# A change to a kernel

A Trainium2 kernel in raw Bass. Each change is traced through the code before it is run; then its result is given, and at the end why.

## The inputs

From the reference program:

~~~python
kernel_name = 'mk_cond_seq_d4_seqx_r4_e9a80c'
~~~

The reference program's inputs, by name, type and shape:

~~~text
x: float32 [4, 512, 288]
cond_1152: float32 [4, 288]
L0_cond_w_adaln: float32 [288, 1728]
L0_cond_b_adaln: float32 [1728]
L0_cond_w_qkv: float32 [288, 864]
L0_cond_b_qkv: float32 [864]
L0_cond_w_proj: float32 [288, 288]
L0_cond_b_proj: float32 [288]
L0_cond_w_gate: float32 [288, 4]
L0_cond_w1: float32 [4, 288, 1152]
L0_cond_b1: float32 [4, 1152]
L0_cond_w2: float32 [4, 1152, 288]
L0_cond_b2: float32 [4, 288]
L1_cond_W_qkv: float32 [288, 864]
L1_cond_b_qkv: float32 [864]
L1_cond_W_proj: float32 [288, 288]
L1_cond_b_proj: float32 [288]
L1_cond_W_fc1: float32 [288, 1152]
L1_cond_b_fc1: float32 [1152]
L1_cond_W_fc2: float32 [1152, 288]
L1_cond_b_fc2: float32 [288]
L1_cond_W_ada: float32 [288, 1728]
L1_cond_b_ada: float32 [1728]
L2_cond_P: float32 [288, 64]
L2_cond_W: float32 [2016, 288]
L2_cond_b: float32 [2016]
L3_cond_ln1_w: float32 [288]
L3_cond_ln1_b: float32 [288]
L3_cond_wq: float32 [288, 288]
L3_cond_wk: float32 [288, 288]
L3_cond_wv: float32 [288, 288]
L3_cond_wo: float32 [288, 288]
L3_cond_wo_b: float32 [288]
L3_cond_ln2_w: float32 [288]
L3_cond_ln2_b: float32 [288]
L3_cond_fc1_w: float32 [288, 1152]
L3_cond_fc1_b: float32 [1152]
L3_cond_fc2_w: float32 [1152, 288]
L3_cond_fc2_b: float32 [288]
L3_cond_ada_w: float32 [288, 1728]
L3_cond_ada_b: float32 [1728]
~~~

## The kernel

This version passes the check below. Parts that the changes do not touch are left out, as marked.

~~~python
from contextlib import ExitStack
import numpy as np
import concourse.bass as bass
from concourse import mybir
ALU = mybir.AluOpType
ACT = mybir.ActivationFunctionType
AX = mybir.AxisListType
F32 = mybir.dt.float32
F32R = mybir.dt.float32r
I32 = mybir.dt.int32
B, N, C = 4, 512, 288
NH = 16
HD = C // NH
HID = 4 * C
NE = 4
RD = 64
P = 128
TT = N // P
KC = 3
CW = C // KC
REP = 4
CR = C - 2 * P
NJ = HID // P
NQ = 3
NJP = NJ // NQ
AHEAD = 3
HG = 4
NG = NH // HG
HT = P // HD
QT = -(-2 * NH // HT)
QR = [HD * min(HT, 2 * NH - HT * i) for i in range(QT)]
NU = TT * HG
# ... lines 33 to 44 left out
FWD_AT = B * NG * len(FWD_KT)
assert FWD_AT + NE * B * len(FWD_J) == RD and B * NG * TT == RD
RSQRT_MAGIC = 0x5F3759DF
def other_work(g, kt, place, prev, nxt, l):
# ... lines 49 to 64 left out
    for kind, arg in work.get((kt, place), []):
        if kind == "P" and g and not nxt:
            continue
        if kind == "R" and g + arg >= NG and not nxt:
            continue
        if kind in ("on", "rb", "ob") and g == 0 and not prev:
            continue
        if kind[:3] in ("T1", "LN1") and not nxt:
            continue
        if kind[:3] in ("pj", "T2", "LN2", "lg", "lt", "top") and not prev:
# ... lines 75 to 83 left out
        for kt in range(TT):
# ... lines 85 to 90 left out
def banks_of_other_work():
    table = {}
    n = 0
    for g in range(NG):
        for kt in range(TT):
            for place in "ABC":
                for kind, arg in other_work(g, kt, place, True, True, 0):
                    if kind[:2] in ("LN", "to", "rb", "HH"):
# ... lines 99 to 101 left out
                for l in range(2):
                    for kind, arg in other_work(g, kt, place, True, True, l):
                        if kind == "HH":
                            table["HH%d" % l, arg] = 6 + (n - 1) % 2
# ... lines 106 to 111 stand in the diff
    eng.wait_ge(sem, value)
    eng.sem_inc(passed, 1)
def kernel_body(nc, a, out):
    modd = nc.dram_tensor("mod_rows", [NL, B, MOD], F32).ap()
    qkd = nc.dram_tensor("qk_rows", [2 * NH, 2, HD, N], F32).ap()
    vd = nc.dram_tensor("skew_rows", [B, RD * RD], F32).ap()
    with ExitStack() as ctx:
        base = [nc.sbuf_base + 31 & ~31]
        def put(name, shape, dt, at):
            size = 4 * int(np.prod(shape[1:]))
            assert at + size <= nc.sbuf_usable_end, (name, at + size)
            return nc.alloc_sbuf_tensor_at(name, shape, dt, offset=at), at + (size + 31 & ~31)
        def keep(name, shape, dt=F32):
            t, base[0] = put(name, shape, dt, base[0])
# ... lines 126 to 128 left out
        h2T = keep("h2T", [P, KC, B * N])
        wqh = keep("wqh", [P, 2, 3 * C], F32R)
        wqraw, _ = put("wqraw", [P, KC, 3 * C], F32, base[0])
# ... lines 132 to 139 left out
        onesr = keep("onesr", [2, CR], F32R)
# ... lines 141 to 143 left out
        lgT, _ = put("lgT", [NE, N], F32, base[0])
        xn = keep("xn", [P, TT, KC * P])
        hTh = keep("hTh", [P, KC, N], F32R)
        wqt, _ = put("wqt", [P, 3 * C], F32R, base[0])
        hTraw, _ = put("hTraw", [P, KC, N], F32, base[0])
        hTl = keep("hTl", [P, KC, N], F32R)
# ... lines 150 to 152 left out
        qk = keep("qk", [P, 2, 2, N], F32R)
        vaug = keep("vaug", [P, TT, NH, 32])
        mx = keep("mx", [P, NG, TT, HG])
        nm = keep("nm", [P, NG, TT, 2 * HG], F32R)
        oc = keep("oc", [P, N])
# ... lines 158 to 160 left out
        nmT = keep("nmT", [2 * HG, N], F32R)
# ... lines 162 to 171 left out
        hC = keep("hC", [CW, RD])
        hS = keep("hS", [CW, RD])
        hs = keep("hs", [CW, 8])
        hmask = keep("hmask", [CW, RD])
# ... lines 176 to 201 stand in the diff
        EUt, at = put("EUt", [RD, B, C], F32, at)
        zT, zat = put("zT", [RD, N], F32, region)
        xT, _ = put("xT", [CW, KC, N], F32, zat)
# ... lines 205 to 211 stand in the diff
        skew, at = put("skew", [RD, B, RD], F32, at)
        sx, at = put("sx", [RD, 2, B, RD], F32, at)
        ey, at = put("ey", [RD, 2, 2, B, RD], F32, at)
        eye8, at = put("eye8", [RD, 2, B, RD], F32, at)
        assert at <= nc.sbuf_usable_end
        ps = ctx.enter_context(nc.psum_tensor("ps", [P, 8, N], F32))
        def bank(i):
            return ps[:, i, :]
        names = """ld_const ld_x ld_cond ld_wf0 ld_wf1 ld_ada0 ld_ada1 ld_skew ld_gate ld_w ld_p silu_done
            skew_mm skew_out skew_stored0 skew_stored1 sk_tr sk_dve ex_mm ex_ev mod_mm mod_cp mod_rep mod_stored mod_tr md_step
            ln1_step ln2_step xn1_ready xn2_ready xc1_ready xc2_ready tr1_done tr2_done h1_ready h2_ready
            h1r_done h1h_done wq_hi wq_ready qk_mm hi_done lo_done qk_st stack_ld0 stack_ld1 stack_ld2 stack_ld3 ones_ld
            v_mm v_ready max_mm mx_done nh_done nm_ready nm_tr nmT_ready nm_ld0 nm_ld1 st_mm exp_done pv_done
            oc_done on_mm rec_done rbc_ready ob_tr oT_ready pj_mm xa_g xa_done
            lg_mm lg_cp lg_tr tk_step tk_in tk_exp tk_r cw_ready
            ld_wp0 ld_wp1 ld_wp2 ld_b2 hi_w w1_ready w2_ready hh_done hs_done
            fc1_mm gf_done gh_done gl_done fc2_mm evac_done gm_done xm_done
            hh_init hh_step hh_ready hh_mm hh_cp hh_up u_tr u_cp eu_mm eu_cp xc_done xt_tr xt_cp z_mm z_cp r_mm xr_done
            out_done setup_done sp_passed pool_passed dve_passed pe_passed""".split()
        S = {n: ctx.enter_context(nc.semaphore(n)) for n in names}
        block = ctx.enter_context(nc.Block())
        @block.sync
        def _(sp):
            for dst, src in ((ident[:, :], a["ident"]), (cols[:, :, :], a["cols"]),
                             (lowmask[:, :, :, :], a["lowmask"]),
                             (wgate[:, :, :], a["w_gate"].rearrange("c p e -> p c e")), (masks[:, :], a["masks"]),
                             (onesr[:, :].bitcast(F32), a["ones"]), (selden[:, :], a["selden"]), (eye8[:, :, :, :], a["eye8"])):
                sp.dma_start(dst, src).then_inc(S["ld_const"], 16)
            sp.dma_start(silu[0:CW, :, :], a["condT"].rearrange("(c p) b -> p c b", p=CW)).then_inc(S["ld_cond"], 16)
            def load_wf(k):
                src = a["w_skew"][:, k * 1024:(k + 1) * 1024]
                sp.dma_start(wf[0:CW, k % 2, 0:2, :], src[0:2 * CW].rearrange("(c p) n -> p c n", p=CW)).then_inc(S[f"ld_wf{k % 2}"], 16)
                sp.dma_start(wf[:, k % 2, 2, :], src[2 * CW:C + 1]).then_inc(S[f"ld_wf{k % 2}"], 16)
            def load_ada(l):
                src = a["w_ada"][l]
                sp.dma_start(ada[0:CW, l % 2, 0:2, :], src[0:2 * CW].rearrange("(c p) n -> p c n", p=CW)).then_inc(S[f"ld_ada{l % 2}"], 16)
                sp.dma_start(ada[:, l % 2, 2, :], src[2 * CW:C + 1]).then_inc(S[f"ld_ada{l % 2}"], 16)
# ... lines 249 to 265 left out
            for l in range(NL):
# ... lines 267 to 269 left out
                if l == 0:
                    sp.wait_ge(S["mod_mm"], 4 * NL)
                else:
                    sp.wait_ge(S["fc2_mm"], NJ * B * (NE + l - 1) + 3)
# ... lines 274 to 310 stand in the diff
                        stack(b + (B * l + (g > 0)), (g + 3) % NG)
                        if g != 1:
                            maxima(b * NG + (G0 + g + 1), (g + 1) % NG)
                for g in range(NG - 1):
# ... lines 315 to 317 left out
                def load_piece(p, k):
                    sp.dma_start(w1raw[:, :, NJP * P * k:NJP * P * (k + 1)],
                                 a["w1"][p][:, :, NJP * P * k:NJP * P * (k + 1)].rearrange("c p n -> p c n")).then_inc(S[f"ld_wp{k}"], 16)
                    sp.dma_start(w2raw[:, NJP * k:NJP * (k + 1), :],
                                 a["w2"][p][NJP * P * k:NJP * P * (k + 1)].rearrange("(j p) n -> p j n", p=P)).then_inc(S[f"ld_wp{k}"], 16)
                def load_bias(p):
                    sp.dma_start(b2b[:, p % 2, :], a["b2"][p].partition_broadcast(P)).then_inc(S["ld_b2"], 16)
                p = 0 if l == 0 else NE + l - 1
                sp.wait_ge(S["st_mm"], NU * (NG * B * (l + 1) - 1))
# ... lines 327 to 334 left out
                for p in range(1, NE if l == 0 else 0):
                    for k in range(NQ):
                        sp.wait_ge(S["fc1_mm"], NJ * (B * p - 1) + NJP * (k + 1))
                        sp.wait_ge(S["fc2_mm"], NJ * (B * p - 1) + NJP * (k + 1) + 3)
# ... lines 339 to 342 left out
            with sp.Fori(0, B) as b:
# ... lines 344 to 348 left out
        def _(pool):
# ... lines 350 to 379 left out
            for j in range(RD):
# ... lines 381 to 392 left out
                if j + 1 < RD:
                    row, rest = hr[:, j + 1:RD], hA[:, :, j + 1:RD]
# ... lines 395 to 409 left out
        def _(pe):
            mm, tr = nc.tensor.matmul, nc.tensor.transpose
            pe.sem_inc(S["tr2_done"], 2 * KC)
            pe.sem_inc(S["pv_done"], 16)
            pe.sem_inc(S["fc2_mm"], 3)
            pe.wait_ge(S["silu_done"], 2)
            for n in range(8):
# ... lines 417 to 420 left out
                for c in range(KC):
                    k = CW + (c == KC - 1)
                    ins = mm(ps[0:B, n % 4, :], silu[0:k, c, :], wf[0:k, (n // 2) % 2, c, (n % 2) * 512:(n % 2) * 512 + 512],
# ... lines 424 to 427 left out
            for l in range(NL):
# ... lines 429 to 431 left out
                for n in range(4):
                    for c in range(KC):
                        k = CW + (c == KC - 1)
                        ins = mm(ps[0:B, 4 + n, 0:MC], silu[0:k, c, :], ada[0:k, l % 2, c, n * MC:(n + 1) * MC],
# ... lines 436 to 452 left out
            def pair_products(to, left, right):
                for h in range(2):
                    for b in range(B):
                        q = (h * B + b) * RD
                        ins = mm(ps[0:RD, to, q:q + RD], left[:, 1 - h, b, :], right[:, h, b, :], start=True, stop=True)
# ... lines 458 to 463 left out
                e = (TAYLOR - 1 + n) % 2
                pair_products(2 + e, ey[:, e], ey[:, e])
            def products(c, wh, wl, h_high, h_low):
# ... lines 467 to 475 stand in the diff
                        pe.wait_ge(S[reads[n][0]], reads[n][1])
                    reads[n] = (sem, value)
                    return n
                def qk_tile(i, tile):
                    n = bank_free("P", tile, "lo_done", i * QT + (tile + 1))
                    rows, o = QR[tile], HT * HD * tile
                    for c in range(KC):
                        if tile == 0:
                            pe.wait_ge(S["h1_ready"], i * KC + (c + 1))
                        for k, (w, h) in enumerate(products(c, wqh, wql, hTh, hTl)):
                            ins = mm(ps[0:rows, n, :], w[:, c, o:o + rows], h[:, c, :], start=(c == 0 and k == 0), stop=(c == KC - 1))
                    ins.then_inc(S["qk_mm"], 1)
                def v_tile(t):
                    n = bank_free("V", t, "v_ready", it * TT + (t + 1))
                    for c in range(KC):
                        for k, (w, h) in enumerate(products(c, wqh, wql, hTh, hTl)):
                            ins = mm(ps[:, n, 0:C], h[:, c, t * P:(t + 1) * P], w[:, c, 2 * C:3 * C], start=(c == 0 and k == 0), stop=(c == KC - 1))
                    ins.then_inc(S["v_mm"], 1)
                def turn_maxima(g):
                    n = bank_free("R", g % NG, "nmT_ready", G + (g + 1))
                    pe.wait_ge(S["nm_ready"], G + (g + 1))
                    for qt in range(TT):
                        ins = tr(ps[0:2 * HG, n, qt * P:(qt + 1) * P], nm[:, g % NG, qt, :].bitcast(F32), ident[:, :])
                    ins.then_inc(S["nm_tr"], 1)
                def row_sums(g):
                    n = bank_free("on", g % NG, "rec_done", G + (g + 1))
                    pe.wait_ge(S["oc_done"], G + (g + 2))
                    for qt in range(TT):
                        ins = mm(ps[:, n, qt * HG:(qt + 1) * HG], oc[:, qt * P:(qt + 1) * P], selden[:, :], start=True, stop=True)
                    ins.then_inc(S["on_mm"], 1)
                def turn_reciprocals(g):
                    n = bank_free("ob", g % NG, "oT_ready", G + (g + 2))
                    pe.wait_ge(S["rbc_ready"], G + (g + 1))
                    for qt in range(TT):
                        ins = tr(ps[:, n, qt * P:(qt + 1) * P], rbc[:, qt, :, :].rearrange("p h r -> p (h r)"), ident[:, :])
                    ins.then_inc(S["ob_tr"], 1)
                def turn_layernorm(which, c, i):
                    ready, done, read = (("xn1_ready", "tr1_done", "h1r_done"), ("xn2_ready", "tr2_done", "h2_ready"))[which - 1]
# ... lines 514 to 520 left out
                    ins.then_inc(S[done], 1)
                def projection(t, i):
# ... lines 523 to 525 left out
                    for g in range(NG):
                        ins = mm(ps[:, n, 0:C], oT[:, g, t * P:(t + 1) * P], wproj[:, g, :], start=(g == 0), stop=(g == NG - 1))
                    ins.then_inc(S["pj_mm"], 1)
                def gate_logits(i, bb):
                    n = bank_free("lg", 0, "lg_cp", i + 1)
                    pe.wait_ge(S["h2_ready"], i * KC + KC)
                    for c in range(KC):
                        ins = mm(ps[0:NE, n, :], wgate[:, c, :], h2T[:, c, bass.ds(bb * N, N)], start=(c == 0), stop=(c == KC - 1))
# ... lines 534 to 540 left out
                def reflect(s):
                    done = b * (FWD_AT // B) + s if l == 0 else b * (RD // B) + (RD + s)
                    n = bank_free(f"HH{l}", s, "hh_cp", done + 1)
                    wait_alone(pe, S["hh_ready"], done + 1, S["pe_passed"])
# ... lines 545 to 567 stand in the diff
                    if kt == 0:
                        pe.wait_ge(S["oc_done"], G + (g + 1))
                    if g == 0:
                        pe.wait_ge(S["v_ready"], it * TT + (kt + 1))
                    for i in range(HG):
                        ins = mm(ps[32 * i:32 * i + 32, 4, :], vaug[:, kt, g % NG * HG + i, :], pT[:, kt % 2 * HG + i, :],
                                 start=(kt == 0), stop=(kt == TT - 1), tile_position=(0, 32 * i))
                    ins.then_inc(S["pv_done"], 1)
                def tiles(g, kt, which):
                    for i in which:
                        score_tiles(g, kt, (i,))
                        if g + 2 < NG or nxt:
                            max_tiles(g + 2, kt, (i,), 2 * NU)
                def others(g, kt, place):
                    for kind, arg in other_work(g, kt, place, prev, nxt, l):
# ... lines 583 to 604 left out
                def pv(g, kt):
                    if kt:
                        value_products(g, kt - 1)
                    elif g or prev:
                        value_products(g - 1, TT - 1)
                def all_read():
                    for sem, value in reads.values():
                        pe.wait_ge(S[sem], value)
                def start():
# ... lines 614 to 621 left out
                    pe.wait_ge(S["wq_ready"], l + 1)
                    for tile in range(QT - 1):
# ... lines 624 to 626 left out
                    for g in range(2):
                        for qt in range(TT):
                            max_tiles(g, qt, range(HG), 0)
                            if l == 0 and TT * g + qt < DOUBLINGS - KC - QT + 1:
                                double(KC + QT - 1 + TT * g + qt)
                    turn_maxima(0)
# ... lines 633 to 639 stand in the diff
                    turn_reciprocals(NG - 1)
                    for t in range(TT):
                        projection(t, it)
                    p = 0 if l == 0 else NE + l - 1
# ... lines 644 to 650 left out
                    all_read()
                return start, steps, end
            def fc1(p, first, it, j):
                if first and j % NJP == 0:
                    pe.wait_ge(S["w1_ready"], NQ * p + j // NJP + 1)
                pe.wait_ge(S["gh_done"], it * NJ + (j + 1))
                o = j * P
                for c in range(KC):
                    if j == 0:
                        pe.wait_ge(S["hs_done"], it * KC + (c + 1))
                    for n, (w, h) in enumerate(products(c, w1h, w1l, hh, hl)):
                        ins = mm(bank(j % 3), w[:, c, o:o + P], h[:, c, :], start=(c == 0 and n == 0), stop=(c == KC - 1))
                ins.then_inc(S["fc1_mm"], 1)
            def fc2(p, first, it, j):
                if first and j % NJP == 0:
                    pe.wait_ge(S["w2_ready"], NQ * p + j // NJP + 1)
                pe.wait_ge(S["gl_done"], it * NJ + (j + 4))
                for t in range(TT):
                    if j == 0:
                        pe.wait_ge(S["evac_done"], it * TT + (t + 1))
                    for n, (g, w) in enumerate(((gh, w2h), (gh, w2l), (gl, w2h))):
                        ins = mm(ps[:, 4 + t, 0:C], g[:, j % 3, t * P:(t + 1) * P], w[:, j, :], start=(j == 0 and n == 0),
                                 stop=(j == NJ - 1 and n == 2))
                ins.then_inc(S["fc2_mm"], 1)
            def mlp(p, b, first, prev, done, moe):
                it = b + B * p
                for j in range(NJ):
                    if j >= done:
                        fc1(p, first, it, j)
                    if j == 1 and prev:
                        fc2(p - first, False, it - 1, NJ - 1)
                    if j >= 2:
                        fc2(p, first, it, j - 2)
# ... lines 684 to 687 left out
                fc2(p, first, it, NJ - 2)
            def rotation_matrices():
# ... lines 690 to 694 left out
                for b in range(B):
                    ins = mm(ps[0:RD, 4 + b, 0:C], GE[:, b, :], hU[:, :], start=True, stop=True)
                ins.then_inc(S["eu_mm"], 1)
                pe.wait_ge(S["eu_cp"], 1)
            def rotation():
                pe.wait_ge(S["evac_done"], TT * B * (NE + 1) + TT)
                for b in range(B):
# ... lines 702 to 711 left out
                    for c in range(KC):
                        pe.wait_ge(S["xt_cp"], b * KC + (c + 1))
                        ins = mm(ps[0:RD, 3, :], U[:, c, :], xT[:, c, :], start=(c == 0), stop=(c == KC - 1))
                    ins.then_inc(S["z_mm"], 1)
                    pe.wait_ge(S["z_cp"], b + 1)
                    for t in range(TT):
                        if b:
                            pe.wait_ge(S["xr_done"], (b - 1) * TT + t + 1)
                        ins = mm(ps[:, 4 + t, 0:C], zT[:, t * P:(t + 1) * P], EUt[:, b, :], start=True, stop=True)
                        ins.then_inc(S["r_mm"], 1)
            for l in range(NL):
# ... lines 723 to 734 stand in the diff
                    p = e if l == 0 else NE + l - 1
                    mlp(p, 0, True, e > 0, 0 if e else AHEAD, l == 0)
                    with pe.Fori(1, B) as b:
                        mlp(p, b, False, True, 0, l == 0)
                fc2(p, False, B * p + B - 1, NJ - 1)
        @block.scalar
        def _(act):
# ... lines 742 to 755 left out
            def qkv_weights_high(l):
                act.wait_ge(S["ld_w"], 48 * (l + 1))
                A(wqh[:, :, :], wqraw[:, 0:2, :], ACT.Copy).then_inc(S["wq_hi"], 1)
                A(wqt[:, :], wqraw[:, 2, :], ACT.Copy).then_inc(S["wq_hi"], 1)
            for l in range(NL):
# ... lines 761 to 769 left out
                A(modx[:, :, :].rearrange("b s (r c) -> b s r c", c=CR), modsb[:, :].rearrange("b (s c) -> b s c", c=C)[:, :, 2 * P:C].unsqueeze(2)
                  .to_broadcast([B, 6, REP, CR]), ACT.Copy).then_inc(S["mod_rep"], 1)
                act.dma_start(modd[l], modsb[:, :]).then_inc(S["mod_stored"], 16)
            def hidden_tile(l, e, it, j):
                act.wait_ge(S["fc1_mm"], it * NJ + (j + 1))
                act.wait_ge(S["gl_done"], it * NJ + (j + 1))
                act.wait_ge(S["fc2_mm"], it * NJ + (j + 1))
                gelu, bias = ACT.Gelu if l == 2 else ACT.Gelu_apprx_tanh, cols[:, l, COL_FC + NJ * e + j:COL_FC + NJ * e + j + 1]
                A(gf[:, j % 3, :], bank(j % 3), gelu, bias=bias).then_inc(S["gf_done"], 1)
                A(gh[:, j % 3, :], bank(j % 3), gelu, bias=bias).then_inc(S["gh_done"], 1)
            def products_out(n, done, cols=2 * RD):
                act.wait_ge(S["hh_mm"], done + 1)
                A(hR[:, 0:cols], ps[0:CW, n, 0:cols], ACT.Copy).then_inc(S["hh_cp"], 1)
            def weights_high(p, k):
                act.wait_ge(S[f"ld_wp{k}"], 32 * (p + 1))
                o = slice(NJP * P * k, NJP * P * (k + 1))
                if NQ * p + k:
                    act.wait_ge(S["w1_ready"], NQ * p + k)
                A(w1h[:, :, o], w1raw[:, 0:2, o], ACT.Copy).then_inc(S["hi_w"], 1)
                A(w1t[:, :], w1raw[:, 2, o], ACT.Copy).then_inc(S["hi_w"], 1)
                A(w2h[:, NJP * k:NJP * (k + 1), :], w2raw[:, NJP * k:NJP * (k + 1), :], ACT.Copy).then_inc(S["hi_w"], 1)
            def attention_work(l, b, prev, nxt):
                G, it = b * NG + B * NG * l, b + B * l
                def high_part(i, tile):
                    act.wait_ge(S["qk_mm"], i * QT + (tile + 1))
                    if not (isinstance(i, int) and i == 0 and tile < 2):
                        act.wait_ge(S["qk_st"], i * 32 * QT + 32 * max(0, tile - 1))
                    rows = QR[tile]
                    A(qk[0:rows, tile % 2, 0, :], ps[0:rows, BANK["P", tile], :], ACT.Identity, bias=cols[0:rows, l, tile:tile + 1]).then_inc(S["hi_done"], 1)
# ... lines 799 to 805 stand in the diff
                    if which == 1:
                        act.wait_ge(S["v_mm"], i * TT) if not (isinstance(i, int) and i == 0) else None
                        dst = hTraw[:, c, :]
                    else:
                        dst = h2T[:, c, bass.ds(bb * N, N)]
                    A(dst, ps[:, BANK[f"T{which}", c], :], ACT.Identity, bias=modcol[:, l, 2 * which - 2, c, bass.ds(bb, 1)],
                      scale=modcol[:, l, 2 * which - 1, c, bass.ds(bb, 1)]).then_inc(S[("h1r_done", "h2_ready")[which - 1]], 1)
                def split_high(c, i):
                    act.wait_ge(S["h1r_done"], i * KC + (c + 1))
                    A(hTh[:, c, :], hTraw[:, c, :], ACT.Copy).then_inc(S["h1h_done"], 1)
                def spread_reciprocals(g):
                    act.wait_ge(S["rec_done"], G + (g + 1))
                    A(rbc[:, :, :, :], rsm[:, :, :].unsqueeze(3).to_broadcast([P, TT, HG, 32]), ACT.Copy).then_inc(S["rbc_ready"], 1)
                def sums_out(g):
                    act.wait_ge(S["pv_done"], G * TT + (TT * (g + 1) + 16))
                    act.wait_ge(S["oT_ready"], G + (g + 1))
                    A(oc[:, :], bank(4), ACT.Copy).then_inc(S["oc_done"], 1)
                def exps(g, kt, which):
                    if not nxt and g == NG - 1 and kt == TT - 1 and which[0] == 0:
                        weights_high(0 if l == 0 else NE + l - 1, 0)
                    for i in which:
                        act.wait_ge(S["st_mm"], G * NU + (NU * g + kt * HG + i + 1))
                        act.wait_ge(S["pv_done"], G * TT + (TT * g + kt + 15))
                        A(pT[:, kt % 2 * HG + i, :], bank(2 + i % 2), ACT.Exp, scale=SCALE).then_inc(S["exp_done"], 1)
# ... lines 830 to 835 left out
                def reflect_out(s):
                    done = b * (FWD_AT // B) + s if l == 0 else b * (RD // B) + (RD + s)
                    products_out(BANK[f"HH{l}", s], done, (2 - l) * RD)
                def others(g, kt, place):
                    for kind, arg in other_work(g, kt, place, prev, nxt, l):
# ... lines 841 to 857 left out
                def pv(g, kt):
                    if kt == 0 and (g or prev):
                        sums_out(g - 1)
                def start():
# ... lines 862 to 864 left out
                    for tile in range(QT - 1):
# ... lines 866 to 880 left out
            def mlp(l, e, p, b, first, last, done=0):
                it = b + B * p
                for j in range(NJ):
                    for k in weights_at(j, first, last):
                        weights_high(p + (k == 0), k)
                    if j >= done:
# ... lines 887 to 889 left out
            for l in range(NL):
# ... lines 891 to 900 left out
                        A(zT[:, :], ps[0:RD, 3, :], ACT.Copy).then_inc(S["z_cp"], 1)
                act.wait_ge(S["md_step"], 18 * (l + 1))
                act.wait_ge(S["wq_ready"], l + 1)
                attention_work(l, 0, False, True)[0]()
# ... lines 905 to 911 stand in the diff
                if l == 1:
                    act.wait_ge(S["u_tr"], 1)
                    A(hU[:, :], ps[0:RD, 3, 0:C], ACT.Copy).then_inc(S["u_cp"], 1)
                    act.wait_ge(S["eu_mm"], 1)
                    A(EUt[:, :, :], ps[0:RD, 4:8, 0:C], ACT.Copy).then_inc(S["eu_cp"], 1)
                passes = NE if l == 0 else 1
                for e in range(passes):
                    p = e if l == 0 else NE + l - 1
                    mlp(l, e, p, 0, True, False, 0 if e else AHEAD)
                    with act.Fori(1, B - 1) as b:
# ... lines 922 to 926 left out
        def _(dve):
# ... lines 928 to 934 left out
            def layernorm(which, i, b, eps, parts, xn_free=None):
# ... lines 936 to 943 left out
                for part in parts:
                    if part in "ab":
                        for t in (0, 1) if part == "a" else (2, 3):
                            step(V.bn_stats(stats[:, t, :], xrow(b, t)), t == TT - 1)
                    if part == "c":
# ... lines 949 to 953 left out
                    if part in "def":
# ... lines 955 to 957 left out
                    if part == "g":
                        assert k[0] == LN_STEPS, k
                        if xn_free:
                            dve.wait_ge(*xn_free)
                    if part in "gh":
                        for t in (0, 1) if part == "g" else (2, 3):
                            V.tensor_scalar(xn[:, t, 0:C], xrow(b, t), mv[:, t, 0:1], y[:, t:t + 1],
                                            ALU.subtract, ALU.mult).then_inc(S[f"xn{which}_ready"], 1)
                    if part == "h":
                        dve.wait_ge(S[f"xn{which}_ready"], i * TT + TT)
                        V.tensor_copy(xn[:, :, C:KC * P].rearrange("p t (r c) -> p t r c", c=CR),
                                      xn[:, :, 2 * P:C].unsqueeze(2).to_broadcast([P, TT, REP - 1, CR])).then_inc(S[f"xc{which}_ready"], 1)
# ... lines 970 to 986 left out
            def qkv_weights_low(l):
                dve.wait_ge(S["wq_hi"], 2 * (l + 1))
                V.tensor_tensor(wql[:, 0:2, :], wqraw[:, 0:2, :], wqh[:, :, :].bitcast(F32), ALU.subtract)
                V.scalar_tensor_tensor(out=wql[:, 2, :], in0=wqt[:, :].bitcast(F32), scalar=masks[:, 1:2], in1=wqraw[:, 2, :],
                                       op0=ALU.mult, op1=ALU.add).then_inc(S["wq_ready"], 1)
# ... lines 992 to 1023 left out
            def hidden_low(it, j):
                dve.wait_ge(S["gh_done"], it * NJ + (j + 4))
                V.tensor_tensor(gl[:, j % 3, :], gf[:, j % 3, :], gh[:, j % 3, :].bitcast(F32), ALU.subtract).then_inc(S["gl_done"], 1)
            def split_input(i, b):
                if not (isinstance(i, int) and i == 0):
                    dve.wait_ge(S["fc1_mm"], i * NJ)
                for c in range(KC):
                    V.tensor_copy(hh[:, c, :], h2T[:, c, bass.ds(b * N, N)]).then_inc(S["hh_done"], 1)
                for c in range(KC):
                    dve.wait_ge(S["hh_done"], i * KC + (c + 1))
                    src = h2T[:, c, bass.ds(b * N, N)]
                    if c < 2:
                        V.tensor_tensor(hl[:, c, :], src, hh[:, c, :].bitcast(F32), ALU.subtract).then_inc(S["hs_done"], 1)
                    else:
                        V.scalar_tensor_tensor(out=hl[:, c, :], in0=hh[:, c, :].bitcast(F32), scalar=masks[:, 0:1], in1=src,
                                               op0=ALU.mult, op1=ALU.add).then_inc(S["hs_done"], 1)
            def weights_low(p, k):
                o, q = slice(NJP * P * k, NJP * P * (k + 1)), slice(NJP * k, NJP * (k + 1))
# ... lines 1042 to 1044 left out
                V.scalar_tensor_tensor(out=w1l[:, 2, o], in0=w1t[:, :].bitcast(F32), scalar=masks[:, 1:2], in1=w1raw[:, 2, o],
                                       op0=ALU.mult, op1=ALU.add).then_inc(S["w1_ready"], 1)
                dve.wait_ge(S["hi_w"], n + 3)
                V.tensor_tensor(w2l[:, q, :], w2raw[:, q, :], w2h[:, q, :].bitcast(F32), ALU.subtract).then_inc(S["w2_ready"], 1)
            def attention_work(l, b, prev, nxt):
                G, it = b * NG + B * NG * l, b + B * l
                def low_part(i, tile):
                    dve.wait_ge(S["hi_done"], i * QT + (tile + 1))
                    rows, slot = QR[tile], tile % 2
                    V.scalar_tensor_tensor(out=qk[0:rows, slot, 1, :], in0=ps[0:rows, BANK["P", tile], :], scalar=cols[0:rows, l, tile:tile + 1],
                                           in1=qk[0:rows, slot, 0, :].bitcast(F32), op0=ALU.add, op1=ALU.subtract).then_inc(S["lo_done"], 1)
                def split_h1(i, c):
                    dve.wait_ge(S["h1h_done"], i * KC + (c + 1))
                    if c < 2:
                        V.tensor_tensor(hTl[:, c, :], hTraw[:, c, :], hTh[:, c, :].bitcast(F32), ALU.subtract).then_inc(S["h1_ready"], 1)
# ... lines 1060 to 1069 stand in the diff
                    dve.wait_ge(S["nh_done"], G + (g + 1))
                    V.scalar_tensor_tensor(out=nm[:, g % NG, :, HG:2 * HG], in0=mx[:, g % NG, :, :], scalar=-1.0,
                                           in1=nm[:, g % NG, :, 0:HG].bitcast(F32), op0=ALU.mult, op1=ALU.subtract).then_inc(S["nm_ready"], 1)
                def v_out(t):
                    dve.wait_ge(S["v_mm"], it * TT + (t + 1))
                    dve.wait_ge(S["pv_done"], it * 16 + 16)
                    V.tensor_tensor(vaug[:, t, :, 0:HD], ps[:, BANK["V", t], 0:C].rearrange("p (h d) -> p h d", h=NH),
                                    vbias[:, :].rearrange("p (h d) -> p h d", h=NH), ALU.add).then_inc(S["v_ready"], 1)
                def reciprocals(g):
                    dve.wait_ge(S["on_mm"], G + (g + 1))
                    V.reciprocal(rsm[:, :, :].rearrange("p t h -> p (t h)"), ps[:, BANK["on", g % NG], 0:NU]).then_inc(S["rec_done"], 1)
                def normalise(g):
                    dve.wait_ge(S["ob_tr"], G + (g + 1))
# ... lines 1083 to 1089 left out
                def tiles(g, kt, which):
                    if not nxt and g == NG - 1 and kt == TT - 1 and which[0] == 0:
                        weights_low(0 if l == 0 else NE + l - 1, 0)
                    if g + 2 < NG or nxt:
                        maxima(g + 2, kt, which, 2 * NU)
                        if kt == TT - 1 and which[-1] == HG - 1:
                            negate(g + 2)
                def others(g, kt, place):
                    for kind, arg in other_work(g, kt, place, prev, nxt, l):
# ... lines 1099 to 1112 left out
                        elif kind[:3] == "LN2":
                            layernorm(2, it - 1, b - 1, EPS[l], kind[3], (S["tr1_done"], it * KC + (2 * KC if nxt else KC)))
# ... lines 1115 to 1135 left out
                def end():
                    reciprocals(NG - 1)
                    normalise(NG - 1)
                    dve.wait_ge(S["st_mm"], NU * NG * B * (l + 1))
# ... lines 1140 to 1149 left out
            def top2(b, lt_bank):
# ... lines 1151 to 1161 left out
                V.tensor_tensor(e1, lg, tkm[:, 0, :].unsqueeze(2).to_broadcast([P, TT, NE]), ALU.subtract).then_inc(S["tk_in"], 1)
# ... lines 1163 to 1172 left out
                step(V.tensor_reduce(tkm[:, 1, :], sel, AX.X, ALU.add))
                V.reciprocal(tkm[:, 0, :], tkm[:, 1, :]).then_inc(S["tk_r"], 1)
                dve.wait_ge(S["tk_r"], b + 1)
                V.tensor_tensor(cw[:, bass.ds(b * TT, TT), :], sel, tkm[:, 0, :].unsqueeze(2).to_broadcast([P, TT, NE]),
                                ALU.mult).then_inc(S["cw_ready"], 1)
                assert k[0] == 9, k
            def bias_out(p, i):
                dve.wait_ge(S["fc2_mm"], i * NJ + (NJ + 3))
                if not (isinstance(i, int) and i == 0):
                    dve.wait_ge(S["xm_done"], i * TT)
                for t in range(TT):
                    V.tensor_tensor(tmp[:, t, :], ps[:, 4 + t, 0:C], b2b[:, p % 2, :], ALU.add).then_inc(S["evac_done"], 1)
            def add_mlp(l, e, i, b, t):
                dve.wait_ge(S["evac_done"], i * TT + (TT + t + 1))
                src = tmp[:, t, :]
                if l == 0:
                    V.scalar_tensor_tensor(out=src, in0=src, scalar=cw[:, bass.ds(b * TT + t, 1), e:e + 1].rearrange("p a n -> p (a n)"),
                                           in1=gate_row(b), op0=ALU.mult, op1=ALU.mult).then_inc(S["gm_done"], 1)
                else:
                    V.tensor_tensor(src, src, gate_row(b), ALU.mult).then_inc(S["gm_done"], 1)
                dve.wait_ge(S["gm_done"], i * TT + (t + 1))
                V.tensor_tensor(xrow(b, t), xrow(b, t), src, ALU.add).then_inc(S["xm_done"], 1)
            def mlp(l, e, p, b, prev, next_batch, first, last, ahead=False, done=0):
                it = b + B * p
                for j in range(NJ):
                    for k in weights_at(j, first, last):
                        weights_low(p + (k == 0), k)
                    if j == NJ - 1 and next_batch is not None:
# ... lines 1201 to 1205 left out
                    if j >= done:
                        hidden_low(it, j)
                    if prev is not None:
                        if j == 1:
                            bias_out(prev[0], it - 1)
                        if 2 <= j < 2 + TT:
                            add_mlp(l, prev[1], it - 1, prev[2], j - 2)
            dve.wait_ge(S["mod_stored"], 16 * NL)
            for l in range(NL):
# ... lines 1215 to 1219 left out
                        if b < 2:
                            dve.wait_ge(S["xr_done"], TT)
                            layernorm(1, B * l, 0, EPS[l], ("abcd", "efgh")[b])
                dve.wait_ge(S["ld_gate"], 32 * l + 16)
# ... lines 1224 to 1230 stand in the diff
                dve.wait_ge(S["ld_gate"], 32 * l + 32)
                dve.wait_ge(S["h2_ready"], KC * B * (l + 1))
                passes = NE if l == 0 else 1
                for e in range(passes):
# ... lines 1235 to 1237 left out
                    with dve.Fori(1, B - 1) as b:
# ... lines 1239 to 1246 left out
def kernel(**inputs):
# ... lines 1248 to 1251 left out
    def split_heads(w, bias):
        o = np.zeros((NH, 32, C), f)
        o[:, :HD] = w.reshape(NH, HD, C)
        o[0, HD] = bias
        return o.reshape(NG, P, C)
    def chunks(w, times):
        o = np.zeros((KC, P, w.shape[1]), f)
        o[0:2] = w[:2 * P].reshape(2, P, -1)
        for i in range(times):
            o[2, CR * i:CR * (i + 1)] = w[2 * P:]
        return o
    def by_group(w):
        qk = w[:, :2 * C].reshape(-1, 2, NG, HG * HD).transpose(0, 2, 1, 3).reshape(-1, 2 * C)
        return np.concatenate([qk, w[:, 2 * C:]], 1)
# ... lines 1266 to 1275 left out
    for l in range(NL):
        for i in range(QT):
            cols[:QR[i], l, i] = by_group(qkv_b[l][None])[0, HT * HD * i:HT * HD * i + QR[i]]
        for i, v in enumerate(ln[l]):
            cols[:, l, COL_LN + KC * i:COL_LN + KC * (i + 1)] = chunks(v[:, None], REP)[:, :, 0].T
        for e, v in enumerate(fc1_b[l]):
            cols[:, l, COL_FC + NJ * e:COL_FC + NJ * (e + 1)] = v.reshape(NJ, P).T
# ... lines 1283 to 1312 left out
~~~

## The check

Each version is built for the chip and then run in the instruction-level simulator with its race detector on. The run must end, and the outputs must be finite and agree with the reference within bounds. A version can fail by a data race, a semaphore race, a deadlock, NaN or inf, wrong values, a read of memory that it has not written, or a refusal by the build. The simulator fills memory that was never written with NaN and refuses most reads of bytes that still belong to an earlier tile.

## Change 1, to the kernel above

~~~diff
--- before.py
+++ after.py
@@ -106,6 +106,11 @@
     return table
 BANK = banks_of_other_work()
 MAX_BANKS = (0, 1, 5)
+HALF = P // 2
+NPAIR = NH // 2
+KMAX = 3 * HD
+KROW = KMAX + 2
+HEAD = (1, 0, 3, 2)
 def weights_at(j, first, last):
     return [k for k, at, when in ((0, 6, last), (1, 0, first), (2, 4, first)) if when and j == at]
 def wait_alone(eng, sem, value, passed):
@@ -176,26 +181,29 @@
         hones = keep("hones", [CW, CW])
         hr = keep("hr", [CW, 2 * RD])
         region = base[0]
-        qs, at = put("qs", [P, NH, N], F32R, region)
-        ks, at = put("ks", [P, NH, N], F32R, at)
+        qs, at = put("qs", [P, 2, NPAIR, N], F32R, region)
+        ks, at = put("ks", [P, 2, NPAIR, N], F32R, at)
         oT, at = put("oT", [P, NG, N], F32, at)
         pT, at = put("pT", [P, 2 * HG, N], F32, at)
         shared = at
+        last_q = region + 2 * NH * N * 4 - NPAIR * N * 4 - 2 * N * 4
+        last_k = region + 2 * NH * N * 4 - 2 * N * 4
         w1h, at = put("w1h", [P, 2, HID], F32R, region)
         w1l, at2 = put("w1l", [P, KC, HID], F32R, at)
         w1raw, at = put("w1raw", [P, KC, HID], F32, at)
-        w1t, at = put("w1t", [P, NJP * P], F32R, at)
-        hh, at = put("hh", [P, KC, N], F32R, at)
-        assert region + 3 * HG * N * 4 <= at <= region + NH * N * 4
-        w2h, at = put("w2h", [P, NJ, C], F32R, region + NH * N * 4)
+        w2h, at = put("w2h", [P, NJ, C], F32R, at)
         w2l, at2 = put("w2l", [P, NJ, C], F32R, at)
         w2raw, at = put("w2raw", [P, NJ, C], F32, at)
-        assert at <= region + (NH + 3 * HG) * N * 4
+        assert at <= last_q
+        hh, at = put("hh", [P, KC, N], F32R, at)
         hl, at = put("hl", [P, KC, N], F32R, at)
+        b2b, at = put("b2b", [P, 2, C], F32, at)
+        assert at >= last_q + 2 * N * 4
+        w1t, at = put("w1t", [P, NJP * P], F32R, at)
+        assert at <= last_k
         gf, at = put("gf", [P, 3, N], F32, at)
         gh, at = put("gh", [P, 3, N], F32R, at)
         gl, at = put("gl", [P, 3, N], F32R, at)
-        b2b, at = put("b2b", [P, 2, C], F32, at)
         hU, _ = put("hU", [RD, C], F32, at)
         tmp, at = put("tmp", [P, TT, C], F32, at)
         assert at <= shared
@@ -205,7 +213,7 @@
         assert at <= shared
         ada, at = put("ada", [CW + 1, 2, KC, MOD], F32, region)
         wf, at = put("wf", [CW + 1, 2, KC, 1024], F32, at)
-        assert at >= region + 2 * NH * N * 4
+        assert at >= last_k + 2 * N * 4
         vsb, at = put("vsb", [B, 2, 512], F32, at)
         modsb, at = put("modsb", [B, MOD], F32, at)
         modx, at = put("modx", [B, 6, P], F32, at)
@@ -274,37 +282,43 @@
                 if l:
                     sp.wait_ge(S["xm_done"], TT * B * (NE + l - 1))
                 sp.dma_start(gates[:, :, :], modd[l, :, 2 * C:3 * C].partition_broadcast(P)).then_inc(S["ld_gate"], 16)
-                sp.dma_start(ks[4 * HD:4 * HD + 2, :, :].rearrange("r h (t n) -> r (h t) n", n=CR).bitcast(F32),
-                             onesr[:, :].bitcast(F32).unsqueeze(1).to_broadcast([2, NH * N // CR, CR])).then_inc(S["ones_ld"], 16)
+                for e in range(2):
+                    sp.dma_start(ks[HALF * e + KMAX:HALF * e + KROW, :, :, :].rearrange("r a h (t n) -> r (a h t) n", n=CR).bitcast(F32),
+                                 onesr[:, :].bitcast(F32).unsqueeze(1).to_broadcast([2, NH * N // CR, CR])).then_inc(S["ones_ld"], 16)
                 def store_tile(i, tile):
                     o = HT * tile
-                    if not (isinstance(i, int) and i == 0):
+                    if i:
                         for g in range(o // (2 * HG), (o + QR[tile] // HD - 1) // (2 * HG) + 1):
-                            wait_alone(sp, S[f"stack_ld{g}"], i * 80, S["sp_passed"])
+                            sp.wait_ge(S[f"stack_ld{g}"], i * 128)
                     for part, done in enumerate(("hi_done", "lo_done")):
-                        wait_alone(sp, S[done], i * QT + (tile + 1), S["sp_passed"])
+                        sp.wait_ge(S[done], i * QT + tile + 1)
                         sp.dma_start(qkd[o:o + QR[tile] // HD, part], qk[0:QR[tile], tile % 2, part, :].bitcast(F32)).then_inc(S["qk_st"], 16)
-                    wait_alone(sp, S["qk_st"], i * 32 * QT + 32 * (tile + 1), S["sp_passed"])
                 def stack(i, g):
                     if g == 0:
                         store_tile(i, 0)
                     store_tile(i, g + 1)
-                    wait_alone(sp, S["pv_done"], i * NU + (TT * g + TT), S["sp_passed"])
-                    heads, o = slice(HG * g, HG * g + HG), 2 * HG * g
-                    for to, row, src in ((qs, 0, qkd[o:o + HG]), (qs, 2, qkd[o:o + HG]), (ks, 0, qkd[o + HG:o + 2 * HG]),
-                                         (ks, 2, qkd[o + HG:o + 2 * HG, 1:2]), (ks, 3, qkd[o + HG:o + 2 * HG, 0:1])):
-                        src = src.rearrange("h a d n -> (a d) h n")
-                        sp.dma_start(to[HD * row:HD * row + src.shape[0], heads, :].bitcast(F32), src).then_inc(S[f"stack_ld{g}"], 16)
+                    sp.wait_ge(S["qk_st"], i * 32 * QT + 32 * (g + 2))
+                    if i % B >= 2:
+                        sp.wait_ge(S["st_mm"], NU * (NG * (i - 2) + g + 1))
+                    o = 2 * HG * g
+                    for to, row, src in ((qs, 0, qkd[o:o + HG]), (qs, 2 * HD, qkd[o:o + HG, 0:1]), (ks, 0, qkd[o + HG:o + 2 * HG, 0:1]),
+                                         (ks, HD, qkd[o + HG:o + 2 * HG])):
+                        for e in range(2):
+                            part = src.rearrange("(p e) a d n -> e (a d) p n", e=2)[e]
+                            at = HALF * e + row
+                            sp.dma_start(to[at:at + part.shape[0], i % 2, 2 * g:2 * g + 2, :].bitcast(F32), part).then_inc(S[f"stack_ld{g}"], 16)
                 def maxima(G, g):
                     sp.wait_ge(S["nmT_ready"], G + 1)
                     for row in range(2):
-                        sp.dma_start(qs[4 * HD + row:4 * HD + row + 1, HG * g:HG * g + HG, :].bitcast(F32),
-                                     nmT[HG * row:HG * row + HG, :].bitcast(F32)).then_inc(S[f"nm_ld{g % 2}"], 16)
+                        for e in range(2):
+                            at = HALF * e + KMAX + row
+                            sp.dma_start(qs[at:at + 1, G // NG % 2, 2 * g:2 * g + 2, :].bitcast(F32),
+                                         nmT[HG * row + 2 * e:HG * row + 2 * e + 2, :].bitcast(F32)).then_inc(S[f"nm_ld{g % 2}"], 16)
                 G0 = NG * B * l
                 for g in range(3):
                     stack(B * l, g)
                 maxima(G0, 0)
-                with sp.Fori(0, B - 1) as b:
+                for b in range(B - 1):
                     for g in range(NG):
                         if g == 1:
                             maxima(b * NG + (G0 + g + 1), g + 1)
@@ -467,9 +481,8 @@
                 return ((wh, h_high), (wh, h_low), (wl, h_high)) if c < 2 else ((wl, h_low),)
             def over_partitions(n, cols):
                 mm(ps[0:CW, n, 0:cols], hones[:, :], hr[:, 0:cols], start=True, stop=True).then_inc(S["hh_mm"], 1)
-            def attention_work(l, b, prev, nxt):
+            def attention_work(l, b, prev, nxt, reads):
                 G, it = b * NG + B * NG * l, b + B * l
-                reads = {}
                 def bank_free(kind, key, sem, value):
                     n = BANK[kind, key]
                     if n in reads:
@@ -545,23 +558,27 @@
                     over_partitions(n, (2 - l) * RD)
                 def max_tiles(g, qt, which, first):
                     if qt == 0 and which[0] == 0:
-                        pe.wait_ge(S[f"stack_ld{g % NG}"], G * 20 + (80 * (g // NG) + 80))
+                        pe.wait_ge(S[f"stack_ld{g % NG}"], 128 * (it + g // NG + 1))
                     for i in which:
                         u = NU * g + qt * HG + i
                         v = u - first
                         if u >= 3 or not isinstance(G, int) or G > 0:
                             pe.wait_ge(S["mx_done"], G * NU + (u - min(v, 2)))
-                        h = (g % NG) * HG + i
-                        ins = mm(bank(MAX_BANKS[v % 3]), qs[0:4 * HD, h, qt * P:(qt + 1) * P], ks[0:4 * HD, h, :], start=True, stop=True)
+                        h = (g % NG) * HG + HEAD[i]
+                        at, buf = HALF * (h % 2), (b + g // NG) % 2
+                        ins = mm(bank(MAX_BANKS[v % 3]), qs[at:at + KMAX, buf, h // 2, qt * P:(qt + 1) * P], ks[at:at + KMAX, buf, h // 2, :],
+                                 start=True, stop=True, tile_position=(at, 0))
                         ins.then_inc(S["max_mm"], 1)
                 def score_tiles(g, kt, which):
                     if kt == 0 and which[0] == 0:
-                        pe.wait_ge(S[f"nm_ld{g % 2}"], G * 16 + (32 * (g // 2) + 32))
-                        pe.wait_ge(S["ones_ld"], 16 * (l + 1))
+                        pe.wait_ge(S[f"nm_ld{g % 2}"], G * 32 + 64 * (g // 2) + 64)
+                        pe.wait_ge(S["ones_ld"], 32 * (l + 1))
                     for i in which:
                         h = g * HG + i
                         pe.wait_ge(S["exp_done"], G * NU + (NU * g + kt * HG + i + 1))
-                        ins = mm(bank(2 + i % 2), ks[0:4 * HD + 2, h, kt * P:(kt + 1) * P], qs[0:4 * HD + 2, h, :], start=True, stop=True)
+                        at = HALF * (h % 2)
+                        ins = mm(bank(2 + i % 2), ks[at:at + KROW, b % 2, h // 2, kt * P:(kt + 1) * P], qs[at:at + KROW, b % 2, h // 2, :],
+                                 start=True, stop=True, tile_position=(at, 0))
                         ins.then_inc(S["st_mm"], 1)
                 def value_products(g, kt):
                     pe.wait_ge(S["exp_done"], G * NU + (NU * g + kt * HG + HG + 2))
@@ -633,7 +650,6 @@
                     all_read()
                 def steps():
                     walk(tiles, others, pv)
-                    all_read()
                 def end():
                     value_products(NG - 1, TT - 1)
                     row_sums(NG - 1)
@@ -723,12 +739,13 @@
                 if l == 2:
                     rotation()
                 pe.wait_ge(S["ld_w"], 48 * (l + 1))
-                attention_work(l, 0, False, True)[0]()
-                attention_work(l, 0, False, True)[1]()
-                with pe.Fori(1, B - 1) as b:
-                    attention_work(l, b, True, True)[1]()
-                attention_work(l, B - 1, True, False)[1]()
-                attention_work(l, B - 1, True, False)[2]()
+                reads = {}
+                attention_work(l, 0, False, True, reads)[0]()
+                attention_work(l, 0, False, True, reads)[1]()
+                for b in range(1, B - 1):
+                    attention_work(l, b, True, True, reads)[1]()
+                attention_work(l, B - 1, True, False, reads)[1]()
+                attention_work(l, B - 1, True, False, reads)[2]()
                 if l == 1:
                     rotation_matrices()
                 for e in range(NE if l == 0 else 1):
@@ -799,7 +816,7 @@
                 def maxima_out(g):
                     act.wait_ge(S["nm_tr"], G + (g + 1))
                     if not (isinstance(G, int) and G + g == 0):
-                        act.wait_ge(S[f"nm_ld{(g - 1) % 2}"], G * 16 + (32 * ((g - 1) // 2) + 32))
+                        act.wait_ge(S[f"nm_ld{(g - 1) % 2}"], G * 32 + 64 * ((g - 1) // 2) + 64)
                     A(nmT[:, :], ps[0:2 * HG, BANK["R", g % NG], :], ACT.Copy).then_inc(S["nmT_ready"], 1)
                 def layernorm_out(which, c, i, bb):
                     act.wait_ge(S[f"tr{which}_done"], i * KC + (c + 1 + 2 * KC * (which == 2)))
@@ -905,7 +922,7 @@
                 if l == 0:
                     act.wait_ge(S["setup_done"], 1)
                 attention_work(l, 0, False, True)[1]()
-                with act.Fori(1, B - 1) as b:
+                for b in range(1, B - 1):
                     attention_work(l, b, True, True)[1]()
                 attention_work(l, B - 1, True, False)[1]()
                 attention_work(l, B - 1, True, False)[2]()
@@ -1060,10 +1077,12 @@
                     else:
                         V.scalar_tensor_tensor(out=hTl[:, c, :], in0=hTh[:, c, :].bitcast(F32), scalar=masks[:, 0:1], in1=hTraw[:, c, :],
                                                op0=ALU.mult, op1=ALU.add).then_inc(S["h1_ready"], 1)
+                def column(i):
+                    return HEAD[i] % 2 * 2 + HEAD[i] // 2
                 def maxima(g, qt, which, first):
                     for i in which:
                         dve.wait_ge(S["max_mm"], G * NU + (NU * g + qt * HG + i + 1))
-                        V.tensor_reduce(mx[:, g % NG, qt, i:i + 1], bank(MAX_BANKS[(NU * g + qt * HG + i - first) % 3]), AX.X, ALU.max).then_inc(S["mx_done"], 1)
+                        V.tensor_reduce(mx[:, g % NG, qt, column(i):column(i) + 1], bank(MAX_BANKS[(NU * g + qt * HG + i - first) % 3]), AX.X, ALU.max).then_inc(S["mx_done"], 1)
                 def negate(g):
                     dve.wait_ge(S["mx_done"], G * NU + NU * (g + 1))
                     V.tensor_scalar(nm[:, g % NG, :, 0:HG], mx[:, g % NG, :, :], -1.0, None, ALU.mult).then_inc(S["nh_done"], 1)
@@ -1224,7 +1243,7 @@
                 dve.wait_ge(S["ld_w"], 48 * (l + 1))
                 attention_work(l, 0, False, True)[0]()
                 attention_work(l, 0, False, True)[1]()
-                with dve.Fori(1, B - 1) as b:
+                for b in range(1, B - 1):
                     attention_work(l, b, True, True)[1]()
                 attention_work(l, B - 1, True, False)[1]()
                 attention_work(l, B - 1, True, False)[2]()
~~~

### Trace

1. The diff, in order.
 - Constants: `HALF`=64, `NPAIR`=8, `KMAX`=54, `KROW`=56, `HEAD`=(1,0,3,2).
 - Layout: `qs`, `ks` become [P,2,8,512]; the MLP buffers and `b2b` move; `last_q`, `last_k` appear. The ada/wf assert changes.
 - SP: ones go to two halves (`ones_ld` +32). `store_tile` loses its closing `qk_st` wait. `stack` waits `qk_st`, then `st_mm` instead of `pv_done`, and issues 8 DMAs (128). `maxima` issues 4 DMAs (64). The loop is unrolled.
 - PE: `reads` is shared across batches and `all_read` leaves `steps`. Max and score tiles use row tiles at 0 and 64.
 - ACT: `nm_ld` counts change. DVE: `column(i)` for `mx`. Both loops are unrolled.

2. Layout in bytes from `region`. `qs` is 2·8·512·4=32768 and `ks` ends at 65536. `last_q`=65536−16384−4096=45056; `last_k`=61440.
 w1h ends at 9216. w1l and w1raw share 9216..23040. w2h ends at 33408, and w2l and w2raw share up to 43776, under 45056. hh ends at 49920, hl at 56064, b2b at 58368 (needed at least 49152), w1t at 59904 (at most 61440), gf at 66048, gh at 72192, gl at 78336, tmp at 82944. `shared`=65536+8192+16384=90112. ada 41472 plus wf 24576 is 66048, at least 65536. All the asserts hold, assuming MOD=6C=1728.

3. Is `last_q` the right place? The last batch is buffer 1, so group 3 of `qs` lies at 28672..32768, while 45056 is `ks` buffer 0, pair 6. The name is off, so the real overlaps need checking. SP's weight loads follow `st_mm` at `NU * (NG * B * (l + 1) - 1)`, so only group 3 of the last batch is live: qs 28672..32768 and ks 61440..65536. w1raw (9216..23040), w2raw (33408..43776) and b2b (56064..58368) miss both. w2h does cover 28672..32768, but the early piece written inside `exps` is 23040..26496. The other pieces come from `weights_at` in the MLP, after ACT has waited for every `st_mm`. w1t at 58368..59904 is ks buffer 1, pairs 4 and 5, group 2. gf reaches the live ks bytes, but only after `fc1_mm`, and PE issues fc1 after all scores. No overlap survives.

4. Operand contents. qs rows are (hi,lo) at 0..35 and hi at 36..53. ks rows are hi at 0..17 and (hi,lo) at 18..53. The products are hi·hi, lo·hi and hi·lo; only lo·lo is dropped, a second-order term. Rows 54 and 55 hold the negated maxima parts and ones, so `KROW`=56 covers them and half 1 ends at row 120.
 Head 4g+2p+e goes to half e, pair 2g+p by `"(p e) a d n -> e (a d) p n"`. PE reads `HALF * (h % 2)`, `h // 2`, which matches.

5. Maxima order. `column(i)` for HEAD=(1,0,3,2) gives 2,0,3,1: even heads in columns 0 and 1, odd heads in 2 and 3. `nmT[HG * row + 2 * e:...+2]` sends each pair to half e, as needed. `G // NG % 2`: in the last step of batch b the call has G=(b+1)·4+G0, so the next batch's buffer. PE uses `b % 2` with B=4 even, so the parity agrees.

6. Row tiles. Starts of 0 and 64 are legal. The Trainium skill's PSUM page warns that two row tiles may not write one bank at once. Score bank `2 + i % 2` always has one parity of h, so one row tile per bank. Max banks 0, 1, 5 are reused only after `mx_done` for the bank's previous user. Scores (2,3), maxima (0,1,5) and value products (4) are disjoint, and BANK work uses 6 and 7 as far as the printed line shows. No collision follows.

7. Counts. `stack_ld`: 4 sources × 2 halves × 16 = 128; `store_tile` waits `i * 128` and PE `128 * (it + g // NG + 1)`. `nm_ld`: 64 per call, two calls per parity per batch = 128 = 4·32, matching `G * 32 + 64 * (g // 2) + 64`. `ones_ld` is 32 per layer.
 Buffer reuse: `i % B >= 2` waits `st_mm` 16·(4(i−2)+g+1), exactly group g of batch i−2. Batches 0 and 1 of layers 0 and 1 are covered by the `mod_mm` or `xm_done` wait.

8. Removed `all_read`. With `reads` shared, `bank_free` in the next batch still finds the bank's last reader and waits for it; the values are Python integers now that the loops are unrolled. `end` still calls `all_read()`, before MLP banks are written. This closes.

9. `qk_st`. Tile t of a batch is written into `qk` slot t%2 and stored by two DMAs of 16. Is slot reuse still exact? ACT waits `i * 32 * QT + 32 * max(0, tile - 1)`: tile 2 waits for 160i+32, meant as "both stores of tile 0 have landed".
 Before the change each `store_tile` ended with a wait for 160i+32·(tile+1), so tile 1's stores were issued only after tile 0's had completed. At the value 32 no other increment could exist.
 Afterwards `stack(i, 0)` runs `store_tile(i, 0)`, then `store_tile(i, 1)`, and only then waits for 160i+64. Between them stand `stack_ld` and the `hi_done`, `lo_done` waits for tile 1.

10. Does anything else order tile 1's stores after tile 0's? For i=0 `stack_ld` is skipped. `hi_done`≥2 needs `high_part(0, 1)`, which skips `qk_st` as `tile < 2`, and for later i waits only 160i. `lo_done`≥2 is DVE work after that. So tile 0's stores may be in flight while tile 1's two are issued: four DMAs, 64 increments, one semaphore.
 ACT's wait for 32 can then be met by one DMA of tile 0 plus one of tile 1, or by a mixture of partial increments. The Trainium skill's DMA page says that completion is not FIFO per issuing engine, and warns of exactly this case: two DMAs in flight on one semaphore let an intermediate wait pass before the earlier one has landed.
 After passing, ACT writes `qk[0:rows, 0, 0, :]` for tile 2, and DVE later slot 0 part 1, which tile 0's stores may still be reading. The `qk_mm` wait of `high_part` concerns PE only and does not help.

11. The other tiles. Tile 3 waits for 64, and tile 2's stores are issued only after SP itself saw 64: exact. Tile 4 waits for 96 in the same way, and tile 0 of the next batch waits for all 160. Only tile 2 of the batch that opens each layer is ambiguous, already in the first batch. The other DMA counters appear to keep one group in flight per semaphore (`nm_ld` by parity, `stack_ld` by group).

12. Weighing. Layout, head mapping, row tiles, banks and the new counts close. What stays open is `qk_st` at 160i+32, a wait that different increments can meet, with the overwrite of `qk` slot 0 behind it. The ambiguity exists in program order on every run, though actual damage depends on timing. If the simulator treats one queue's DMAs as completing in order, it would not show. The forecast is a semaphore race on `qk_st`, met at ACT's tile 2 in the opening of layer 0.

Verdict before the run: it fails with a semaphore race (chance of passing: 33 in 100).

### Result

The version failed with a semaphore race.

~~~text
SemaphoreRace: Activation (I-14610) waits for semaphore $143 qk_st >= 32, which can be met by SP (I-172) (incremented it to 16), SP (I-174) (incremented it to 32) and also by SP (I-176) (incremented it to 48), SP (I-178) (incremented it to 64): on hardware the wait may pass after either.
~~~

## Trying a fix

Steps 9 and 10 found this: Activation's wait for `qk_st` >= 32 is meant for tile 0's stores, I-172 and I-174, but tile 1's, I-176 and I-178, can supply it. The wait for each tile's total must end every `store_tile`, before the next tile's stores are issued.

~~~diff
--- before.py
+++ after.py
@@ -294,9 +294,9 @@
                         sp.wait_ge(S[done], i * QT + tile + 1)
                         sp.dma_start(qkd[o:o + QR[tile] // HD, part], qk[0:QR[tile], tile % 2, part, :].bitcast(F32)).then_inc(S["qk_st"], 16)
+                    sp.wait_ge(S["qk_st"], i * 32 * QT + 32 * (tile + 1))
                 def stack(i, g):
                     if g == 0:
                         store_tile(i, 0)
                     store_tile(i, g + 1)
-                    sp.wait_ge(S["qk_st"], i * 32 * QT + 32 * (g + 2))
                     if i % B >= 2:
                         sp.wait_ge(S["st_mm"], NU * (NG * (i - 2) + g + 1))
~~~

SP now sees 160i+32 before it issues tile 1's stores, so their increments come after the ones Activation counts. For tile g+1 the moved wait has the same value, 160i+32(g+2), and the same place before the stack loads. It needs only stores already issued, so it adds no deadlock. The counts of `stack_ld`, `nm_ld` and `ones_ld` recount correctly; the risk left is a fault in unprinted lines, or in the new row tiles, that the first message hid. Chance of passing: 82 in 100.

The patched version passed the check.

The pass confirms that ordering tile 1's stores after tile 0's removes the race; the patched version was not run on a chip. It cures the fault and gives up the overlap of those stores. Not "every `store_tile`" needed the wait: after `store_tile(i, g + 1)` it already stood in `stack`, so only tile 0's is new. Nor is it a "must": a semaphore per `qk` slot, in `store_tile`, `stack` and `high_part`, is another place.

## Why change 1 failed

The rule comes from the message and the Trainium skill's DMA page: a wait must be reachable only through the increments it is meant for. Before the change, `store_tile` ended with `wait_alone(sp, S["qk_st"], ...)`, so the next tile's stores were not yet issued.

A chip could be harmed (not run): the page says DMA completion is not FIFO per issuing engine and reports stale data from two in-flight DMAs sharing a semaphore. ACT could overwrite `qk` slot 0 while tile 0's store still reads it.

The trace in hindsight. The forecast was right, and steps 9 and 10 decided it; they hold. Step 8's words that `end` calls `all_read()` "before MLP banks are written" are not shown and are doubtful: `mlp` is first called with `done` = `AHEAD`, so the first three `fc1` tiles, in banks 0 to 2, are issued before it, and the left-out lines between `p = 0 if l == 0 else NE + l - 1` and `all_read()` are the likely place. QT is 5, so 160i holds; step 11's thresholds 64, 96 and 160i are exact because SP waits for the same totals before the next stores. The result settles step 12's doubt about in-order DMA completion: the checker does not assume it. The patched version's pass shows that the checker accepts the counters which step 11 said "appear to" be safe, and the layout and row tiles. Step 3 leaned partly on left-out lines, among them those after `p = 0 if l == 0 else NE + l - 1` in `end`.

To carry over. When a change removes a wait between DMAs that share one semaphore, recheck every intermediate threshold another engine waits for: it is safe if every increment that it does not count is ordered after the wait, or after the increments that it counts. Here SP gave that order by waiting for the same total before it issued the next stores.
